# A change to a kernel

A Trainium2 kernel in raw Bass. Each change is traced through the code before it is run; then its result is given, and at the end why.

## The kernel

This version passes the check below. Parts that the changes do not touch are left out, as marked.

~~~python
import math
from contextlib import ExitStack
import numpy as np
import concourse.bass as bass
from concourse import mybir
TOKENS, CH, HEADS, HD = 4096, 128, 16, 8
P = 128
H = P // 2
TILES = TOKENS // P
SEQ = 1024
BATCH_TILES = SEQ // P
EPS = 1e-5
U = 4
EXPERTS, TOP, INNER, SHARED = 8, 2, 352, 176
IC = 3
SC = 2
SLOTS = 2 * P
REGION = TOKENS + SLOTS
SLOT_TILES = (TOP * TOKENS + EXPERTS * (SLOTS - 1)) // SLOTS
DUMMY = SLOT_TILES - TOP * TOKENS // SLOTS
ROW = 132
DEST, WEIGHT = 128, 129
R = 4
QUADS = TILES // R
XR, KR, TR, VR, GR, SR = 4, 4, 3, 5, 3, 3
LAST_STEP = TILES + 5
SPLIT_FROM = 10
FINALS, FT = 8, TILES // 8
SUMS_ON_DVE = 4
FINALS_ON_DVE = (6,)
YROWS = TOP * TOKENS + (EXPERTS + DUMMY) * SLOTS
FAR_BELOW = -3.0e38
def constants():
# ... lines 34 to 39 left out
    tab = lambda a: np.tile(a.reshape(BATCH_TILES, P, d).transpose(1, 0, 2), (1, TOKENS // SEQ, 1)).reshape(P, TILES * d)
# ... lines 41 to 44 left out
    parts = {"cos": tab(cos), "sin": tab(sin), "tri": tri, "own": own, "center": center, "identity": np.eye(P),
             "spread": (row[:, None] % 32) // HD == np.arange(4)[None, :],
             "countdown": np.tile(EXPERTS - np.arange(EXPERTS)[None, :], (P, 1)),
             "first": np.tile(np.arange(EXPERTS)[None, :] * REGION, (P, 1)),
             "row": np.arange(P)[:, None],
             "small": np.tile(np.array([[CH * EPS, EPS, -0.5]]), (P, 1))}
# ... lines 51 to 54 left out
def index_constants():
    p = np.arange(P)[:, None, None]
    pairs = (np.arange(TOP)[None, None, :] * TOKENS + np.arange(TILES)[None, :, None] + p * TILES).reshape(P, -1)
    return pairs.astype(np.int32)
def pad_rows():
    rows = np.zeros(((EXPERTS + DUMMY) * SLOTS, ROW), np.int32)
    rows[:, DEST] = TOP * TOKENS + np.arange(len(rows))
    return rows.view(np.float32)
def half_constants():
    r = np.arange(P)
    first = np.where(r[:, None] == 0, np.arange(EXPERTS)[None, :] * REGION, 0)
    return np.concatenate([r[:, None] < r[None, :], np.ones((P, P)), first], 1).astype(np.float16)
_, CONST_AT = constants()
CONST_W = sum(w for _, w in CONST_AT.values())
def build(nc, x, xT, Wqkv, Wg1T, Wg2, Wo, ln, gate_w, Wg, Wu, Wd, Sgu, Sd, consts, halves, indices, pads, out):
    f32, f16, i32, u32 = mybir.dt.float32, mybir.dt.float16, mybir.dt.int32, mybir.dt.uint32
    ALU, ACT, AX = mybir.AluOpType, mybir.ActivationFunctionType, mybir.AxisListType
    ctx = ExitStack()
    with ctx:
        sb = lambda n, s, d=f32: ctx.enter_context(nc.sbuf_tensor(n, s, d))
        ps = lambda n, s, d=f32: ctx.enter_context(nc.psum_tensor(n, s, d))
        sem = lambda n: ctx.enter_context(nc.semaphore(n))
        const_sb = sb("const_sb", [P, CONST_W])
        C = lambda k: const_sb[:, CONST_AT[k][0]:CONST_AT[k][0] + CONST_AT[k][1]]
# ... lines 79 to 93 left out
        router_w_hi = sb("router_w_hi", [P, EXPERTS], f16)
        router_w_lo = sb("router_w_lo", [P, EXPERTS], f16)
        silu_warm = sb("silu_warm", [P, 1])
        x_sb = sb("x_sb", [P, TILES, P])
        x1_rows = sb("x1_rows", [P, TILES, TOP, ROW])
        x1_halves = x1_rows[:, :, :, :].bitcast(f16)
        x1T = sb("x1T", [P, 2, TOKENS], f16)
        xT_ring = sb("xT_ring", [P, XR, P])
        qk = sb("qk", [P, KR, 2 * P])
        roped = sb("roped", [P, KR, 2 * P])
        turned_qk = sb("turned_qk", [P, 2, 2 * P])
        turns = sb("turns", [P, TR, 6 * P])
        v_rows = sb("v_rows", [P, KR, 2, P])
# ... lines 107 to 142 left out
        FFN_LOADS = 16 * (3 + 2 + IC)
# ... lines 144 to 173 left out
        rows = nc.dram_tensor("rows", [(EXPERTS + 1) * REGION, ROW], f32).ap()
        row_halves = rows.bitcast(f16)
        ydram = nc.dram_tensor("ydram", [YROWS, P], f32).ap()
# ... lines 177 to 185 left out
        logits_ps = b_p[:, 3 * P:3 * P + R * EXPERTS]
# ... lines 187 to 221 left out
        bank_p_written = sem("bank_p_written")
# ... lines 223 to 226 left out
        x_summed = sem("x_summed")
        x1_stats = sem("x1_stats")
        x1_moments = sem("x1_moments")
        x1_shift_done = sem("x1_shift_done")
        x1_done = sem("x1_done")
        x1_lo_done = sem("x1_lo_done")
        x1T_loaded = [sem(f"x1T_loaded{k}") for k in range(R)]
        rows_doubled = [sem(f"rows_doubled{k}") for k in range(2)]
        logits_read = sem("logits_read")
        marks_summed = sem("marks_summed")
        countdown_set = sem("countdown_set")
        route_step = sem("route_step")
        choice_marked = sem("choice_marked")
# ... lines 240 to 283 left out
        UPS_IN_STEPS, DOWNS_IN_STEPS = len(up_at), len(down_at)
        def tile(t):
            return 0 <= t < TILES
        def quad_routed(s):
            t = s - 5
            return t // R if tile(t) and t % R == R - 1 else None
        def rank_step(g):
            return R * g + R - 1 + 5 + (2 if g < QUADS - 1 else 1)
        def quad_ranked(s):
            return next((g for g in range(QUADS) if rank_step(g) == s), None)
        def quad_second(s):
            return quad_routed(s - 1) if quad_routed(s - 1) != QUADS - 1 and quad_routed(s) != QUADS - 1 else quad_routed(s)
        def summed(q, n):
            return x_sb[:, FT * q + n, :] if q < SUMS_ON_DVE else sum_banks[q][:, n * P:(n + 1) * P]
        def slot_steps(eng, body, n, after, peel):
            for i in range(peel):
                for j in range(U):
                    body(i, j)
            if peel < n // U:
                with eng.Fori(peel, n // U) as i:
                    for j in range(U):
                        body(i, j)
            for step in range(n // U * U, n + after):
                body(step // U, step % U)
        def exists(t, n=SLOT_TILES):
            return not isinstance(t, int) or 0 <= t < n
        def stage(i, j, lag):
            k = j + lag
            return exists(U * i + k), U * i + k, k % U, i + k // U
        @block.sync
        def _(sp):
# ... lines 315 to 321 left out
            for b in range(4):
                sp.dma_start(x_sb[:, 8 * b:8 * b + 8, :], x[SEQ * b:SEQ * (b + 1), :].rearrange("(t p) c -> p t c", p=P)).then_inc(x_loaded, 16)
            sp.dma_start(rows[EXPERTS * REGION:EXPERTS * REGION + DUMMY * SLOTS, :], pads[EXPERTS * SLOTS:, :]).then_inc(dummy_rows_stored, 16)
            w_down_chunks = w_down[:, :, :].rearrange("p e (c h) -> p e c h", c=IC)
# ... lines 326 to 335 left out
                    for c in range(IC):
                        n = min(P, INNER - c * P)
                        sp.dma_start(w_down_chunks[0:n, :, c, :], Wd[:, c * P:c * P + n, :].rearrange("e i h -> i e h")).then_inc(ffn_loaded, 16)
            def turn_x1(t):
                if not tile(t):
                    return
                sp.wait_ge(x1_lo_done, t + 1)
                sp.dma_start_transpose(x1T[:, :, t * P:(t + 1) * P], x1_halves[:, t, 0, 0:2 * P]).then_inc(x1T_loaded[t % R], 16)
                if t % R == R - 1:
                    quad = x1_halves[:, t + 1 - R:t + 1, :, 0:2 * P]
                    sp.dma_start(quad[:, :, 1, :], quad[:, :, 0, :]).then_inc(rows_doubled[t // R % 2], 16)
            for t in range(XR, TILES):
                sp.wait_ge(turned, t - XR + 1)
                sp.dma_start(xT_ring[:, t % XR, :], xT[:, t * P:(t + 1) * P]).then_inc(xT_loaded[t % XR], 16)
                if t % 2 == 0:
                    load_ffn(t // 2 - XR // 2)
                turn_x1(t - 7)
# ... lines 353 to 366 left out
            def load(i, j):
                t = U * i + j
                at = sp.value_load(tile_list[0:1, bass.ds(2 * t, 1)], min_val=0, max_val=EXPERTS * REGION + (DUMMY - 1) * SLOTS)
                at = sp.snap(at)
                if exists(t - U):
                    sp.wait_ge(expert_up_done[IC - 1], t - U + 1)
                    sp.wait_ge(table_loaded, 16)
                sp.dma_start_transpose(slots_T[:, j, :, :], row_halves[bass.ds(at, SLOTS), 0:2 * P]).then_inc(slots_loaded[j], 16)
                if exists(t - U):
                    sp.wait_ge(y_scattered[j], 32 * i)
                    sp.wait_ge(table_loaded, 16)
                sp.dma_start(slot_meta[:, j, :, :], rows[bass.ds(at, SLOTS), DEST:DEST + 2].rearrange("(b p) w -> p b w", p=P)).then_inc(meta_loaded[j], 16)
# ... lines 379 to 388 left out
            for q in range(FINALS):
# ... lines 390 to 392 left out
                else:
                    sp.wait_ge(normalised, FT * (q + 1 - on_dve))
                sp.dma_start(out[q * FT * P:(q + 1) * FT * P, :].rearrange("(t p) c -> p t c", p=P), x_sb[:, FT * q:FT * q + FT, :]).then_inc(out_stored, 16)
            sp.wait_ge(out_stored, 16 * FINALS)
            for k in range(U):
                sp.wait_ge(y_scattered[k], 32 * ((SLOT_TILES - k + U - 1) // U))
        @block.tensor
        def _(pe):
            pe.wait_ge(weights_loaded, 128)
            def proj(t):
                if not tile(t):
                    return
                pe.wait_ge(xT_loaded[t % XR], 16 * (t // XR + 1))
                if tile(t - 1):
                    pe.wait_ge(v_done, t)
                x_t = xT_ring[:, t % XR, :]
                nc.tensor.matmul(b_in[:, 0:3 * P], x_t, w_raw[:, :], start=True, stop=True).then_inc(projected, 1)
            def turn(t):
                if not tile(t):
                    return
                pe.wait_ge(roped_done, t + 1)
                if tile(t - 1):
                    pe.wait_ge(turns_copied, t); pe.wait_ge(gate_tanh_done, t)
                nc.tensor.matmul(gate_ps, w_gate[:, :], xT_ring[:, t % XR, :], start=True, stop=True)
                nc.tensor.transpose(b_turn[:, 0:P], roped[:, t % KR, P:2 * P], C("identity"))
                nc.tensor.transpose(b_turn[:, P:2 * P], roped[:, t % KR, 0:P], C("identity")).then_inc(turned, 1)
# ... lines 419 to 432 left out
            def products_of(t):
                if not tile(t):
                    return
                pe.wait_ge(v_done, t + 1)
                if tile(t - 1):
                    pe.wait_ge(products_masked, t)
                k = t % KR
                nc.tensor.matmul(products_ps, roped[:, k, P:2 * P], v_rows[:, k, :, :].rearrange("p a n -> p (a n)"), start=True, stop=True).then_inc(products_done, 1)
            def attend(t):
                if not tile(t):
# ... lines 443 to 456 left out
                            scores = masked_energies[:, t % 2, g, P * c + H * j:P * c + H * j + H]
                            mm = nc.tensor.matmul(outT[32 * g:32 * g + 32, H * c:H * c + H], v_spread[:, t % VR, c, 2 * g + j, :], scores,
                                                  start=False, stop=(j == 1), tile_position=(0, 32 * g), skip_group_check=True)
                mm.then_inc(attended, 1)
            def bank_p(s):
                routed = quad_routed(s - 1)
                if not (tile(s - 2) or tile(s - 5) or quad_ranked(s) is not None):
                    return
                if tile(s - 3):
                    pe.wait_ge(x_summed, s - 2)
                if routed is not None:
                    pe.wait_ge(logits_read, routed + 1)
                if quad_ranked(s - 1) is not None:
                    pe.wait_ge(rank_read, quad_ranked(s - 1) + 1)
                last = None
                if s == 5:
                    pe.wait_ge(setup_dve, 6)
                if tile(s - 5):
                    t = s - 5
                    pe.wait_ge(x1T_loaded[t % R], 16 * (t // R + 1))
                    o = logits_ps[:, (t % R) * EXPERTS:(t % R + 1) * EXPERTS]
                    xh, xl = x1T[:, 0, t * P:(t + 1) * P], x1T[:, 1, t * P:(t + 1) * P]
                    nc.tensor.matmul(o, xh, router_w_hi[:, :], start=True, stop=False)
                    nc.tensor.matmul(o, xl, router_w_hi[:, :], start=False, stop=False)
                    last = nc.tensor.matmul(o, xh, router_w_lo[:, :], start=False, stop=True)
                ranked = quad_ranked(s)
                if ranked is not None:
                    pe.wait_ge(choice_marked, ranked + 1)
                    if ranked:
                        pe.wait_ge(marks_summed, ranked)
                    marks = chosen[:, ranked % 2, 0:R, :].rearrange("p t e -> p (t e)")
                    earlier_marks = chosen[:, ranked % 2, R:, :].broadcast_to([P, R, EXPERTS])
                    nc.tensor.matmul(rank_ps, earlier_tokens, marks, start=True, stop=True)
                    for d in range(1, R):
                        nc.tensor.matmul(rank_ps[:, d * EXPERTS:], all_ones, marks[:, 0:(R - d) * EXPERTS], start=False, stop=True, skip_group_check=True)
                    ranks = rank_ps.rearrange("p (t e) -> p t e", e=EXPERTS)
                    nc.tensor.matmul(ranks, all_ones, first_places.unsqueeze(1).broadcast_to([P, R, EXPERTS]), start=False, stop=True, skip_group_check=True)
                    last = nc.tensor.matmul(ranks, all_ones, earlier_marks, start=False, stop=True, skip_group_check=True)
                    if ranked == QUADS - 1:
                        for t in range(R + 1):
                            nc.tensor.matmul(ends_ps, all_ones, chosen[:, ranked % 2, t, :], start=(t == 0), stop=False)
                        last = nc.tensor.matmul(ends_ps, all_ones, first_places, start=False, stop=True)
                if tile(s - 2):
                    pe.wait_ge(gated, s - 1)
                    last = nc.tensor.matmul(projected_out, gated_out[:, s % 2, :], rhs2[:, :], start=True, stop=True)
                last.then_inc(bank_p_written, 1)
            def shared_up(q):
                if q == 0:
                    pe.wait_ge(weights_hi_done, 1); pe.wait_ge(weights_lo_done, 1)
                    pe.wait_ge(weights_padded, 4); pe.wait_ge(ffn_loaded, FFN_LOADS)
                    pe.wait_ge(masked[0], TILES); pe.wait_ge(masked[1], TILES); pe.wait_ge(products_masked, TILES)
                for k in range(R):
                    pe.wait_ge(x1T_loaded[k], 16 * (q + 1))
                for c in range(SC):
                    if q:
                        pe.wait_ge(shared_hidden_done, 2 * q - 1 + c)
                    for gu in range(2):
                        bank = shared_up_banks[2 * gu + c]
                        w, wlo = shared_hi[:, gu, c * P:(c + 1) * P], shared_lo[:, gu, c * P:(c + 1) * P]
                        xh, xl = x1T[:, 0, q * 512:(q + 1) * 512], x1T[:, 1, q * 512:(q + 1) * 512]
                        nc.tensor.matmul(bank, w, xh, start=True, stop=False)
                        nc.tensor.matmul(bank, w, xl, start=False, stop=False)
                        nc.tensor.matmul(bank, wlo, xh, start=False, stop=True).then_inc(shared_up_done if gu else shared_gate_done, 1)
            def shared_down(q):
                k = q % 2
                if q == 0:
                    pe.wait_ge(gate_tanh_done, TILES); pe.wait_ge(turns_copied, TILES)
                if q == 1:
                    pe.wait_ge(gated, TILES)
                pe.wait_ge(shared_hidden_done, 2 * q + 2)
                if q >= 2:
# ... lines 528 to 536 left out
            nc.tensor.matmul(b_p[:, P:2 * P], g1T[:, :], g2[:, :], start=True, stop=True)
            nc.tensor.matmul(b_p[:, 2 * P:3 * P], ln_b_cols[:, :], wo[:, :], start=True, stop=True).then_inc(setup_products, 1)
            proj(1)
            pe.wait_ge(setup_act, 4)
# ... lines 541 to 557 left out
            def expert_of(t):
                return pe.value_load(tile_list[0:1, bass.ds(2 * t + 1, 1)], min_val=0, max_val=EXPERTS - 1)
# ... lines 560 to 586 left out
            pe.wait_ge(table_loaded, 16)
            pe.wait_ge(v_done, TILES)
            owner = [expert_of(0)] + [None] * (U - 1)
            shared_down(QUADS - 1)
# ... lines 591 to 593 left out
            def experts(i, j):
                t = U * i + j
                last_owner = owner[j - 1] if j else (expert_of(t - 1) if exists(t - 1) else None)
                if exists(t):
                    if not (isinstance(t, int) and t == 0):
                        owner[j] = expert_of(t)
                    up(i, j, owner[j])
                down(i, j, -1, last_owner)
            slot_steps(pe, experts, SLOT_TILES, 1, SLOT_TILES // U)
            def group(a, q):
                return a[:, FT * q:FT * q + FT, :].rearrange("p t c -> p (t c)")
# ... lines 605 to 608 left out
            for q in range(SUMS_ON_DVE, FINALS):
                pe.wait_ge(results_loaded[q], 32)
                nc.tensor.matmul(sum_banks[q], C("identity"), group(y0, q), start=False, stop=False, skip_group_check=True)
                nc.tensor.matmul(sum_banks[q], C("identity"), group(y1, q), start=False, stop=True, skip_group_check=True).then_inc(results_summed, 1)
        @block.scalar
        def _(act):
# ... lines 615 to 622 left out
            def silu_qk(t):
                act.wait_ge(projected, t + 1)
                if tile(t - KR):
                    act.wait_ge(cos_done, t - KR + 1); act.wait_ge(sin_done, t - KR + 1)
                nc.scalar.activation(qk[:, t % KR, :], b_in[:, 0:2 * P], ACT.Silu).then_inc(qk_silu_done, 1)
# ... lines 628 to 640 left out
            def queries_copy(t):
                if not tile(t):
                    return
                act.wait_ge(turned, t + 1)
                if tile(t - TR):
                    act.wait_ge(attended, t - TR + 1)
                for j in range(4):
                    nc.scalar.activation(turns[:, t % TR, j * P:(j + 1) * P], b_turn[:, P:2 * P], ACT.Copy, scale=C("spread")[:, j:j + 1])
            def keys_copy(t):
                if not tile(t):
                    return
                nc.scalar.activation(turns[:, t % TR, 4 * P:6 * P], b_turn[:, 0:2 * P], ACT.Copy).then_inc(turns_copied, 1)
                if tile(t - GR):
                    act.wait_ge(gated, t - GR + 1)
                nc.scalar.activation(gate_tanh[:, t % GR, :], gate_ps, ACT.Tanh, scale=0.5).then_inc(gate_tanh_done, 1)
            def squares(t):
                if not tile(t):
                    return
                if tile(t - 1):
                    act.wait_ge(squares_summed, t)
                if tile(t - 2):
                    act.wait_ge(var_eps_done, t - 1)
                nc.scalar.activation(squares_out[:, :], projected_out[:, 0:P], ACT.Square, accum_out=stat[:, t % 2, 0:1]).then_inc(squares_summed, 1)
            def normalise(t):
                if not tile(t):
                    return
                act.wait_ge(x1_shift_done, t + 1)
                for to in (x_sb[:, t, :], x1_halves[:, t, 0, 0:P]):
                    ins = nc.scalar.activation(to, x_plus[:, t % 2, :], ACT.Identity, scale=rstd[:, 1 - t % 2, 1:2], bias=x1_shift[:, t % 2:t % 2 + 1])
                ins.then_inc(x1_done, 1)
            def weigh(g):
                act.wait_ge(gap_done, g + 1)
                nc.scalar.activation(gap_tanh[:, :], gap[:, g % 2, :], ACT.Tanh, scale=0.5).then_inc(gap_tanh_done, 1)
                act.wait_ge(gap_tanh_done, g + 1)
                for c in range(TOP):
                    ins = nc.scalar.activation(x1_rows[:, R * g:R * g + R, c, WEIGHT:WEIGHT + 1], gap_tanh[:, :].unsqueeze(2), ACT.Copy,
                                               scale=(0.5, -0.5)[c], bias=0.5)
                ins.then_inc(weighed, 1)
            def split(e):
                if e < 0:
                    act.wait_ge(ffn_loaded, FFN_LOADS)
                    nc.scalar.activation(shared_hi[:, :, 0:SHARED], shared_staged[:, :, :], ACT.Copy).then_inc(weights_hi_done, 1)
                else:
                    nc.scalar.activation(w_hi[:, e, :, 0:INNER], ffn_staged[:, e, :, :], ACT.Copy).then_inc(weights_hi_done, 1)
            def shared(q):
                for c in range(SC):
                    act.wait_ge(shared_gate_done, 2 * q + c + 1)
                    if q >= 2:
                        act.wait_ge(shared_hidden_done, 2 * (q - 2) + c + 1)
                    elif q == 0 and c == 0:
                        act.wait_ge(attended, TILES)
                    nc.scalar.activation(shared_silu_T[:, q % 2, c, :], shared_up_banks[c], ACT.Silu).then_inc(shared_silu_done, 1)
            act.wait_ge(setup_pool, 4)
# ... lines 694 to 701 left out
            for s in range(LAST_STEP + 1):
                if tile(s - 2):
                    act.wait_ge(bank_p_written, s - 1)
                squares(s - 2)
                keys_copy(s)
# ... lines 707 to 719 left out
            def silu(i, j, c):
                t = U * i + j
                if exists(t - 2) and c == 0:
                    act.wait_ge(hidden_done, t - 1)
                act.wait_ge(expert_up_done[c], t + 1)
                nc.scalar.activation(silu_gate[:, j % 2, c, :], up_banks[j % 2][c][:, 0:SLOTS], ACT.Silu).then_inc(expert_silu_done[c], 1)
            def scale(i, j, lag):
                ok, t, k, r = stage(i, j, lag)
                if not ok:
                    return
                act.wait_ge(expert_y_done, t + 1); act.wait_ge(meta_loaded[k], 16 * (r + 1))
                if exists(t - U):
                    act.wait_ge(y_scattered[k], 32 * r)
                for b in range(2):
                    ins = nc.scalar.activation(scaled_y[:, k, b, :], y_ps[k % 2][:, b * P:(b + 1) * P], ACT.Copy, scale=slot_meta[:, k, b, 1:2])
                ins.then_inc(yscaled[k], 1)
            def experts(i, j):
                if exists(U * i + j):
                    for c in range(IC):
                        silu(i, j, c)
                scale(i, j, -1)
# ... lines 741 to 750 left out
        def _(dve):
# ... lines 752 to 756 left out
            def rope_cos(t):
                if not tile(t):
                    return
                dve.wait_ge(qk_silu_done, t + 1)
                if tile(t - KR):
                    dve.wait_ge(turned, t - KR + 1)
                    dve.wait_ge(products_done, t - KR + 1)
                cos = const_sb[:, CONST_AT["cos"][0] + t * HD:CONST_AT["cos"][0] + (t + 1) * HD].unsqueeze(1).broadcast_to([P, 2 * HEADS, HD])
                nc.vector.tensor_tensor(roped[:, t % KR, :].rearrange("p (h d) -> p h d", d=HD),
                                        qk[:, t % KR, :].rearrange("p (h d) -> p h d", d=HD), cos, ALU.mult).then_inc(cos_done, 1)
            def rope_add(t):
                if not tile(t):
                    return
                dve.wait_ge(cos_done, t + 1); dve.wait_ge(sin_done, t + 1)
                nc.vector.tensor_tensor(roped[:, t % KR, :], roped[:, t % KR, :], turned_qk[:, t % 2, :], ALU.add).then_inc(roped_done, 1)
            def mask(t, r):
                if not tile(t):
                    return
                dve.wait_ge(products_done if r else energies_done, t + 1)
                if tile(t - 2):
                    dve.wait_ge(attended, t - 1)
                tri = C("tri").unsqueeze(1).unsqueeze(1).broadcast_to([P, 2, 4, H])
                nc.vector.tensor_tensor(masked_energies[:, t % 2, 2 * r:2 * r + 2, :].rearrange("p c (b n) -> p c b n", n=H),
                                        b_es[:, 2 * r:2 * r + 2, 0:256].rearrange("p c (b n) -> p c b n", n=H), tri, ALU.mult).then_inc(masked[r], 1)
            def mask_products(t):
                if not tile(t):
                    return
                dve.wait_ge(products_done, t + 1)
                if tile(t - 2):
                    dve.wait_ge(attended, t - 1); dve.wait_ge(state_added, t - 1 - (t - 1) // BATCH_TILES)
                nc.vector.tensor_tensor(products[:, t % 2, :, :], products_ps.rearrange("p (a n) -> p a n", a=2),
                                        C("own").unsqueeze(1).broadcast_to([P, 2, P]), ALU.mult).then_inc(products_masked, 1)
            def gate(t):
                if not tile(t):
                    return
                dve.wait_ge(attended, t + 1); dve.wait_ge(gate_tanh_done, t + 1)
                if tile(t - 2):
                    dve.wait_ge(bank_p_written, t - 1)
                nc.vector.scalar_tensor_tensor(out=gated_out[:, t % 2, :], in0=gate_tanh[:, t % GR, :], scalar=1.0, in1=outT,
                                               op0=ALU.add, op1=ALU.mult).then_inc(gated, 1)
            def add_x(t):
                if not tile(t):
                    return
                if t % R == 0:
                    dve.wait_ge(x_biased, t // R + 1)
                dve.wait_ge(powers_done, t + 1)
                if tile(t - 2):
                    dve.wait_ge(x1_done, t - 1)
                nc.vector.scalar_tensor_tensor(out=x_plus[:, t % 2, :], in0=projected_out[:, P:2 * P], scalar=rstd[:, t % 2, 0:1], in1=x_sb[:, t, :],
                                               op0=ALU.mult, op1=ALU.add).then_inc(x_summed, 1)
            def x1_shifted(t):
                if not tile(t):
                    return
                dve.wait_ge(powers_done, t + 2); dve.wait_ge(x1_moments, t + 1)
                nc.vector.scalar_tensor_tensor(out=x1_shift[:, t % 2:t % 2 + 1], in0=stat[:, 1 - t % 2, 1:2], scalar=-1.0, in1=rstd[:, 1 - t % 2, 1:2],
                                               op0=ALU.mult, op1=ALU.mult).then_inc(x1_shift_done, 1)
            def x_stats(t):
                if not tile(t):
                    return
                dve.wait_ge(x_summed, t + 1)
                nc.vector.bn_stats(moment_parts[:, t % 2, :], x_plus[:, t % 2, :]).then_inc(x1_stats, 1)
            def x_moments(t):
                if not tile(t):
                    return
                dve.wait_ge(x1_stats, t + 1)
                nc.vector.bn_aggr(stat[:, 1 - t % 2, 1:3], moment_parts[:, t % 2, :]).then_inc(x1_moments, 1)
            def rows_lo(t):
                if not tile(t):
                    return
                dve.wait_ge(x1_done, t + 1)
                nc.vector.tensor_tensor(x1_halves[:, t, 0, P:2 * P], x_sb[:, t, :], x1_halves[:, t, 0, 0:P], ALU.subtract).then_inc(x1_lo_done, 1)
            link = [0]
            def route(ins):
                link[0] += 1
                ins.then_inc(route_step, 1)
                dve.wait_ge(route_step, link[0])
            wide = lambda a: a.unsqueeze(2).broadcast_to([P, R, EXPERTS])
            countdown = countdown_ps.unsqueeze(1).broadcast_to([P, R, EXPERTS])
            logits = logits_ps.rearrange("p (t e) -> p t e", e=EXPERTS)
            def choose_first(g):
                dve.wait_ge(bank_p_written, R * g + R - 1 + 5 - 1)
                route(nc.vector.tensor_reduce(top_logits[:, 0, :], logits, AX.X, ALU.max))
                route(nc.vector.tensor_tensor(is_top[:, :, :], logits, wide(top_logits[:, 0, :]), ALU.is_equal))
                route(nc.vector.tensor_tensor(is_top[:, :, :], is_top[:, :, :], countdown, ALU.mult))
                route(nc.vector.tensor_reduce(top_score[:, :], is_top[:, :, :], AX.X, ALU.max))
                route(nc.vector.tensor_tensor(one_hot[:, g % 2, 0, :, :], countdown, wide(top_score[:, :]), ALU.is_equal))
                nc.vector.scalar_tensor_tensor(out=rest_logits[:, :, :], in0=one_hot[:, g % 2, 0, :, :], scalar=FAR_BELOW, in1=logits,
                                               op0=ALU.mult, op1=ALU.add).then_inc(logits_read, 1)
            def choose_second(g):
                dve.wait_ge(logits_read, g + 1)
                route(nc.vector.tensor_reduce(top_logits[:, 1, :], rest_logits[:, :, :], AX.X, ALU.max))
                route(nc.vector.tensor_tensor(is_top[:, :, :], rest_logits[:, :, :], wide(top_logits[:, 1, :]), ALU.is_equal))
                route(nc.vector.tensor_tensor(is_top[:, :, :], is_top[:, :, :], countdown, ALU.mult))
                route(nc.vector.tensor_reduce(top_score[:, :], is_top[:, :, :], AX.X, ALU.max))
                route(nc.vector.tensor_tensor(one_hot[:, g % 2, 1, :, :], countdown, wide(top_score[:, :]), ALU.is_equal))
            def mark(g):
                nc.vector.tensor_tensor(chosen[:, g % 2, 0:R, :], one_hot[:, g % 2, 0, :, :], one_hot[:, g % 2, 1, :, :], ALU.add).then_inc(choice_marked, 1)
                if g >= 2:
                    dve.wait_ge(gap_tanh_done, g - 1)
                nc.vector.tensor_tensor(gap[:, g % 2, :], top_logits[:, 0, :], top_logits[:, 1, :], ALU.subtract).then_inc(gap_done, 1)
                if g < QUADS - 1:
                    dve.wait_ge(choice_marked, g + 1)
                    with nc.allow_low_precision("whole numbers up to 32, exact in either type"):
                        nc.vector.tensor_reduce(chosen[:, 1 - g % 2, R, :], chosen[:, g % 2, :, :].rearrange("p t e -> p e t"), AX.X, ALU.add).then_inc(marks_summed, 1)
            def locate(g):
                dve.wait_ge(bank_p_written, rank_step(g) - 1)
                nc.vector.tensor_tensor(picked_places[:, :, :, :], one_hot[:, g % 2, :, :, :],
                                        rank_ps.rearrange("p (t e) -> p t e", e=EXPERTS).unsqueeze(1).broadcast_to([P, TOP, R, EXPERTS]),
                                        ALU.mult).then_inc(rank_read, 1)
                dve.wait_ge(rank_read, g + 1)
                with nc.allow_low_precision("whole numbers below 2^24, exact in either type"):
                    nc.vector.tensor_reduce(place[:, g, :, :], picked_places[:, :, :, :], AX.X, ALU.add).then_inc(placed, 1)
            def shared_add(q):
                dve.wait_ge(shared_y_done, q + 1); dve.wait_ge(x1_done, R * q + R)
                nc.vector.tensor_tensor(x_sb[:, R * q:R * q + R, :], shared_y[q % 2].rearrange("p (t c) -> p t c", t=R), x_sb[:, R * q:R * q + R, :],
                                        ALU.add).then_inc(shared_added, 1)
            def shared_hidden(q):
                if q == 0:
                    dve.wait_ge(attended, TILES)
                for c in range(SC):
                    dve.wait_ge(shared_up_done, 2 * q + c + 1); dve.wait_ge(shared_silu_done, 2 * q + c + 1)
                    if q >= 2 and c == 0:
                        dve.wait_ge(shared_y_done, q - 1)
                    nc.vector.tensor_tensor(shared_hidden_T[:, q % 2, c, :], shared_silu_T[:, q % 2, c, :],
                                            shared_up_banks[2 + c], ALU.mult).then_inc(shared_hidden_done, 1)
            def split_lo(e):
                dve.wait_ge(weights_hi_done, e + 2)
                if e < 0:
                    nc.vector.tensor_tensor(shared_lo[:, :, 0:SHARED], shared_staged[:, :, :], shared_hi[:, :, 0:SHARED], ALU.subtract).then_inc(weights_lo_done, 1)
                else:
                    nc.vector.tensor_tensor(w_lo[:, e, :, 0:INNER], ffn_staged[:, e, :, :], w_hi[:, e, :, 0:INNER], ALU.subtract).then_inc(weights_lo_done, 1)
            table_link = [0]
            def table():
                def chain(ins):
                    table_link[0] += 1
                    ins.then_inc(table_step, 1)
                    dve.wait_ge(table_step, table_link[0])
                dve.wait_ge(bank_p_written, LAST_STEP - 1)
                chain(nc.vector.tensor_copy(base[:, :], ends_ps))
                nc.vector.tensor_copy(ends[:, :], base[:, :]).then_inc(table_made, 1)
                chain(nc.vector.tensor_tensor(pair_counts[:, :], base[:, :], C("first"), ALU.subtract))
                chain(nc.vector.tensor_scalar(counts_up[:, :], pair_counts[:, :], float(SLOTS - 1), None, ALU.add))
                chain(nc.vector.tensor_scalar(tiles_int[:, :], counts_up[:, :], SLOTS.bit_length() - 1, None, ALU.logical_shift_right))
                chain(nc.vector.tensor_copy(tile_sums[0][:, :], tiles_int[:, :]))
# ... lines 901 to 921 left out
            nc.vector.tensor_copy(countdown_ps, C("countdown")).then_inc(countdown_set, 1)
            nc.vector.tensor_copy(router_w_hi[:, :], router_w[:, :]).then_inc(setup_dve, 1)
            dve.wait_ge(setup_dve, 4); dve.wait_ge(countdown_set, 1)
            nc.vector.tensor_tensor(router_w_lo[:, :], router_w[:, :], router_w_hi[:, :], ALU.subtract).then_inc(setup_dve, 1)
            nc.vector.memset(chosen[:, :, :, :], 0.0).then_inc(setup_dve, 1)
            nc.vector.memset(w_hi_rows[:, :, INNER:], 0.0).then_inc(weights_padded, 1)
# ... lines 928 to 930 left out
            dve.wait_ge(indices_loaded, 16); dve.wait_ge(setup_pool, 4)
            nc.vector.tensor_copy(x1_rows[:, :, :, DEST:DEST + 1].bitcast(i32), destinations[:, :].rearrange("p (t c) -> p t c", c=TOP).unsqueeze(3)).then_inc(destinations_set, 1)
            for s in range(LAST_STEP + 1):
                for r in range(2):
# ... lines 935 to 938 left out
                if quad_ranked(s) is not None or quad_routed(s) is not None or quad_second(s) is not None:
                    dve.wait_ge(squares_summed, min(s - 1, TILES))
                if quad_ranked(s) is not None:
                    locate(quad_ranked(s))
# ... lines 943 to 968 left out
            def hidden(i, j, c):
                t = U * i + j
                dve.wait_ge(expert_silu_done[c], t + 1)
                if c == 0 and exists(t - 2):
                    dve.wait_ge(expert_y_done, t - 1)
                ins = nc.vector.tensor_tensor(hidden_T[:, j % 2, c, :], silu_gate[:, j % 2, c, :], up_banks[j % 2][c][:, SLOTS:], ALU.mult)
                if c == IC - 1:
                    ins.then_inc(hidden_done, 1)
            shared_add(QUADS - 1)
            def experts(i, j):
                for c in range(IC):
                    hidden(i, j, c)
            slot_steps(dve, experts, SLOT_TILES, 0, 2)
            def final_scale(q):
                cols = slice(FT * q, FT * q + FT)
                dve.wait_ge(final_recip, q + 1)
                if q not in FINALS_ON_DVE:
                    nc.vector.scalar_tensor_tensor(out=final_shift[:, cols], in0=final_mean_var[:, cols, 0], scalar=-1.0, in1=final_inverse[:, cols],
                                                   op0=ALU.mult, op1=ALU.mult).then_inc(final_rstd, 1)
                    return
                for n in range(FT):
                    t = FT * q + n
                    nc.vector.tensor_scalar(x_sb[:, t, :], summed(q, n), final_mean_var[:, t, 0:1], final_inverse[:, t:t + 1],
                                            ALU.subtract, ALU.mult).then_inc(normalised_by_dve, 1)
            for q in range(FINALS):
                if q < SUMS_ON_DVE:
                    a, b = FT * q, FT * (q + 1)
                    dve.wait_ge(results_loaded[q], 32)
                    nc.vector.tensor_tensor(x_sb[:, a:b, :], x_sb[:, a:b, :], y0[:, a:b, :], ALU.add).then_inc(first_added, 1)
                    dve.wait_ge(first_added, q + 1)
                    nc.vector.tensor_tensor(x_sb[:, a:b, :], x_sb[:, a:b, :], y1[:, a:b, :], ALU.add).then_inc(second_added, 1)
                    dve.wait_ge(second_added, q + 1)
                else:
# ... lines 1002 to 1012 left out
        def _(pool):
# ... lines 1014 to 1018 left out
            nc.gpsimd.memset(x1_rows[:, :, :, P:], 0.0).then_inc(setup_pool, 1)
            pool.wait_ge(weights_loaded, 128)
            def rope_sin(t):
                if not tile(t):
                    return
                pool.wait_ge(qk_silu_done, t + 1)
                if tile(t - 2):
                    pool.wait_ge(roped_done, t - 1)
                sin = const_sb[:, CONST_AT["sin"][0] + t * HD:CONST_AT["sin"][0] + (t + 1) * HD].rearrange("p (s d) -> p s d", s=2)
                sin = sin.unsqueeze(1).broadcast_to([P, 2 * HEADS, 2, HD // 2])
                swapped = bass.AP(qk, offset=(t % KR) * 2 * P + HD // 2, ap=[[KR * 2 * P, P], [HD, 2 * HEADS], [-(HD // 2), 2], [1, HD // 2]])
                nc.gpsimd.tensor_tensor(turned_qk[:, t % 2, :].rearrange("p (h s d) -> p h s d", s=2, d=HD // 2), swapped, sin, ALU.mult).then_inc(sin_done, 1)
            def add_state(t):
                if not tile(t) or (t + 1) % BATCH_TILES == 0:
                    return
                pool.wait_ge(products_masked, t + 1)
                if tile(t + 1 - SR):
                    pool.wait_ge(attended, t + 2 - SR)
                to = states[:, (t + 1) % SR, :]
                if t % BATCH_TILES == 0:
                    nc.gpsimd.tensor_copy(to, products[:, t % 2, 0, :]).then_inc(state_added, 1)
                else:
                    pool.wait_ge(state_added, t - t // BATCH_TILES)
                    nc.gpsimd.tensor_tensor(to, states[:, t % SR, :], products[:, t % 2, 0, :], ALU.add).then_inc(state_added, 1)
            def powers(s):
                if not (tile(s - 2) or tile(s - 3)):
                    return
                if tile(s - 2):
                    pool.wait_ge(squares_summed, s - 1)
                if tile(s - 3):
                    pool.wait_ge(x1_moments, s - 2)
                if tile(s - 5):
                    pool.wait_ge(x1_done, s - 4)
                small = C("small")
                nc.gpsimd.tensor_tensor(var_eps[:, :], bass.AP(stat, offset=3 * (s % 2), ap=[[6, P], [2, 2]]), small[:, 0:2], ALU.add).then_inc(var_eps_done, 1)
                pool.wait_ge(var_eps_done, s - 1)
                nc.gpsimd.tensor_tensor(rstd[:, s % 2, :], var_eps[:, :], small[:, 2:3].broadcast_to([P, 2]), ALU.pow).then_inc(powers_done, 1)
            def scatter(t, c):
                if t % R == 0 and c == 1:
                    pool.wait_ge(rows_doubled[t // R % 2], 16 * (t // R // 2 + 1))
                if t % R == 0 and c == 0:
                    pool.wait_ge(placed, t // R + 1); pool.wait_ge(weighed, t // R + 1); pool.wait_ge(destinations_set, 1)
                    pool.wait_ge(x1_lo_done, t + R)
                nc.gpsimd.indirect_dma_start(out=rows, out_offset=bass.IndirectOffsetOnAxis(ap=place[:, t // R, c, t % R:t % R + 1], axis=0),
                                             in_=x1_rows[:, t, c, :], in_offset=None).then_inc(rows_scattered[t % R], 16)
            def bias(g):
                if g == 0:
                    pool.wait_ge(x_loaded, 64); pool.wait_ge(setup_act, 4)
                xq = x_sb[:, R * g:R * g + R, :]
                nc.gpsimd.tensor_tensor(xq, xq, bias_row[:, :].unsqueeze(1).broadcast_to([P, R, P]), ALU.add).then_inc(x_biased, 1)
# ... lines 1069 to 1086 left out
            def scatter_results(j, n):
                pool.wait_ge(table_made, 1); pool.wait_ge(yscaled[j], n)
                for b in range(2):
                    nc.gpsimd.indirect_dma_start(out=ydram, out_offset=bass.IndirectOffsetOnAxis(ap=slot_meta[:, j, b, 0:1].bitcast(u32), axis=0),
                                                 in_=scaled_y[:, j, b, :], in_offset=None).then_inc(y_scattered[j], 16)
# ... lines 1092 to 1097 left out
            for q in range(FINALS):
                cols = slice(FT * q, FT * q + FT)
                pool.wait_ge(final_moments, FT * (q + 1))
                nc.gpsimd.tensor_tensor(final_var[:, cols], final_mean_var[:, cols, 1],
                                        small[:, 1:2].broadcast_to([P, FT]), ALU.add).then_inc(final_var_eps, 1)
                pool.wait_ge(final_var_eps, q + 1)
                nc.gpsimd.tensor_tensor(final_inverse[:, cols], final_var[:, cols], small[:, 2:3].broadcast_to([P, FT]), ALU.pow).then_inc(final_recip, 1)
def kernel(**inputs):
# ... lines 1106 to 1119 left out
    for name, array in data.items():
        array = _np.ascontiguousarray(array)
        arrays["in_" + name] = array
        args[name] = nc.dram_tensor("in_" + name, array.shape, _mybir.dt.from_np(array.dtype), kind="ExternalInput").ap()
    out = nc.dram_tensor("out_0", (TOKENS, CH), _mybir.dt.float32, kind="ExternalOutput").ap()
# ... lines 1125 to 1128 left out
~~~

## The check

Each version is built for the chip and then run in the instruction-level simulator with its race detector on. The run must end, and the outputs must be finite and agree with the reference within bounds. A version can fail by a data race, a semaphore race, a deadlock, NaN or inf, wrong values, a read of memory that it has not written, or a refusal by the build. The simulator fills memory that was never written with NaN and refuses most reads of bytes that still belong to an earlier tile.

## Change 1, to the kernel above

~~~diff
--- before.py
+++ after.py
@@ -97,7 +97,8 @@
         x_sb = sb("x_sb", [P, TILES, P])
         x1_rows = sb("x1_rows", [P, TILES, TOP, ROW])
         x1_halves = x1_rows[:, :, :, :].bitcast(f16)
-        x1T = sb("x1T", [P, 2, TOKENS], f16)
+        x1T = sb("x1T", [P, TILES, 2, P], f16)
+        x1_quad = sb("x1_quad", [P, 2, R, 2, P], f16)
         xT_ring = sb("xT_ring", [P, XR, P])
         qk = sb("qk", [P, KR, 2 * P])
         roped = sb("roped", [P, KR, 2 * P])
@@ -230,7 +231,7 @@
         x1_shift_done = sem("x1_shift_done")
         x1_done = sem("x1_done")
         x1_lo_done = sem("x1_lo_done")
-        x1T_loaded = [sem(f"x1T_loaded{k}") for k in range(R)]
+        x1T_loaded = [sem(f"x1T_loaded{k}") for k in range(2)]
         rows_doubled = [sem(f"rows_doubled{k}") for k in range(2)]
         logits_read = sem("logits_read")
         marks_summed = sem("marks_summed")
@@ -293,6 +294,10 @@
             return next((g for g in range(QUADS) if rank_step(g) == s), None)
         def quad_second(s):
             return quad_routed(s - 1) if quad_routed(s - 1) != QUADS - 1 and quad_routed(s) != QUADS - 1 else quad_routed(s)
+        def uses_bank_p(s):
+            return tile(s - 2) or quad_routed(s) is not None or quad_ranked(s) is not None
+        def bank_ps_by(s):
+            return sum(uses_bank_p(k) for k in range(s + 1))
         def summed(q, n):
             return x_sb[:, FT * q + n, :] if q < SUMS_ON_DVE else sum_banks[q][:, n * P:(n + 1) * P]
         def slot_steps(eng, body, n, after, peel):
@@ -339,11 +344,13 @@
             def turn_x1(t):
                 if not tile(t):
                     return
-                sp.wait_ge(x1_lo_done, t + 1)
-                sp.dma_start_transpose(x1T[:, :, t * P:(t + 1) * P], x1_halves[:, t, 0, 0:2 * P]).then_inc(x1T_loaded[t % R], 16)
                 if t % R == R - 1:
-                    quad = x1_halves[:, t + 1 - R:t + 1, :, 0:2 * P]
-                    sp.dma_start(quad[:, :, 1, :], quad[:, :, 0, :]).then_inc(rows_doubled[t // R % 2], 16)
+                    g = t // R
+                    sp.wait_ge(x1_lo_done, t + 1)
+                    both = x1_quad[:, g % 2, :, :, :].rearrange("p t a n -> p t (a n)")
+                    sp.dma_start_transpose(x1T[:, R * g:R * g + R, :, :].rearrange("p t a n -> p (t a) n"), both.rearrange("p t n -> p (t n)")).then_inc(x1T_loaded[g % 2], 16)
+                    for c in range(TOP):
+                        sp.dma_start(x1_halves[:, R * g:R * g + R, c, 0:2 * P], both).then_inc(rows_doubled[g % 2], 16)
             for t in range(XR, TILES):
                 sp.wait_ge(turned, t - XR + 1)
                 sp.dma_start(xT_ring[:, t % XR, :], xT[:, t * P:(t + 1) * P]).then_inc(xT_loaded[t % XR], 16)
@@ -460,7 +467,7 @@
                 mm.then_inc(attended, 1)
             def bank_p(s):
                 routed = quad_routed(s - 1)
-                if not (tile(s - 2) or tile(s - 5) or quad_ranked(s) is not None):
+                if not uses_bank_p(s):
                     return
                 if tile(s - 3):
                     pe.wait_ge(x_summed, s - 2)
@@ -471,14 +478,15 @@
                 last = None
                 if s == 5:
                     pe.wait_ge(setup_dve, 6)
-                if tile(s - 5):
-                    t = s - 5
-                    pe.wait_ge(x1T_loaded[t % R], 16 * (t // R + 1))
-                    o = logits_ps[:, (t % R) * EXPERTS:(t % R + 1) * EXPERTS]
-                    xh, xl = x1T[:, 0, t * P:(t + 1) * P], x1T[:, 1, t * P:(t + 1) * P]
-                    nc.tensor.matmul(o, xh, router_w_hi[:, :], start=True, stop=False)
-                    nc.tensor.matmul(o, xl, router_w_hi[:, :], start=False, stop=False)
-                    last = nc.tensor.matmul(o, xh, router_w_lo[:, :], start=False, stop=True)
+                if quad_routed(s) is not None:
+                    g = quad_routed(s)
+                    pe.wait_ge(x1T_loaded[g % 2], 16 * (g // 2 + 1))
+                    for t in range(R * g, R * g + R):
+                        o = logits_ps[:, (t % R) * EXPERTS:(t % R + 1) * EXPERTS]
+                        xh, xl = x1T[:, t, 0, :], x1T[:, t, 1, :]
+                        nc.tensor.matmul(o, xh, router_w_hi[:, :], start=True, stop=False)
+                        nc.tensor.matmul(o, xl, router_w_hi[:, :], start=False, stop=False)
+                        last = nc.tensor.matmul(o, xh, router_w_lo[:, :], start=False, stop=True)
                 ranked = quad_ranked(s)
                 if ranked is not None:
                     pe.wait_ge(choice_marked, ranked + 1)
@@ -505,15 +513,14 @@
                     pe.wait_ge(weights_hi_done, 1); pe.wait_ge(weights_lo_done, 1)
                     pe.wait_ge(weights_padded, 4); pe.wait_ge(ffn_loaded, FFN_LOADS)
                     pe.wait_ge(masked[0], TILES); pe.wait_ge(masked[1], TILES); pe.wait_ge(products_masked, TILES)
-                for k in range(R):
-                    pe.wait_ge(x1T_loaded[k], 16 * (q + 1))
+                pe.wait_ge(x1T_loaded[q % 2], 16 * (q // 2 + 1))
                 for c in range(SC):
                     if q:
                         pe.wait_ge(shared_hidden_done, 2 * q - 1 + c)
                     for gu in range(2):
                         bank = shared_up_banks[2 * gu + c]
                         w, wlo = shared_hi[:, gu, c * P:(c + 1) * P], shared_lo[:, gu, c * P:(c + 1) * P]
-                        xh, xl = x1T[:, 0, q * 512:(q + 1) * 512], x1T[:, 1, q * 512:(q + 1) * 512]
+                        xh, xl = x1T[:, R * q:R * q + R, 0, :], x1T[:, R * q:R * q + R, 1, :]
                         nc.tensor.matmul(bank, w, xh, start=True, stop=False)
                         nc.tensor.matmul(bank, w, xl, start=False, stop=False)
                         nc.tensor.matmul(bank, wlo, xh, start=False, stop=True).then_inc(shared_up_done if gu else shared_gate_done, 1)
@@ -665,7 +672,10 @@
                 if not tile(t):
                     return
                 act.wait_ge(x1_shift_done, t + 1)
-                for to in (x_sb[:, t, :], x1_halves[:, t, 0, 0:P]):
+                if t % R == 0 and t >= 2 * R:
+                    act.wait_ge(x1T_loaded[t // R % 2], 16 * (t // R // 2))
+                    act.wait_ge(rows_doubled[t // R % 2], 32 * (t // R // 2))
+                for to in (x_sb[:, t, :], x1_quad[:, t // R % 2, t % R, 0, :]):
                     ins = nc.scalar.activation(to, x_plus[:, t % 2, :], ACT.Identity, scale=rstd[:, 1 - t % 2, 1:2], bias=x1_shift[:, t % 2:t % 2 + 1])
                 ins.then_inc(x1_done, 1)
             def weigh(g):
@@ -824,7 +834,7 @@
                 if not tile(t):
                     return
                 dve.wait_ge(x1_done, t + 1)
-                nc.vector.tensor_tensor(x1_halves[:, t, 0, P:2 * P], x_sb[:, t, :], x1_halves[:, t, 0, 0:P], ALU.subtract).then_inc(x1_lo_done, 1)
+                nc.vector.tensor_tensor(x1_quad[:, t // R % 2, t % R, 1, :], x_sb[:, t, :], x1_quad[:, t // R % 2, t % R, 0, :], ALU.subtract).then_inc(x1_lo_done, 1)
             link = [0]
             def route(ins):
                 link[0] += 1
@@ -834,7 +844,7 @@
             countdown = countdown_ps.unsqueeze(1).broadcast_to([P, R, EXPERTS])
             logits = logits_ps.rearrange("p (t e) -> p t e", e=EXPERTS)
             def choose_first(g):
-                dve.wait_ge(bank_p_written, R * g + R - 1 + 5 - 1)
+                dve.wait_ge(bank_p_written, bank_ps_by(R * g + R - 1 + 5))
                 route(nc.vector.tensor_reduce(top_logits[:, 0, :], logits, AX.X, ALU.max))
                 route(nc.vector.tensor_tensor(is_top[:, :, :], logits, wide(top_logits[:, 0, :]), ALU.is_equal))
                 route(nc.vector.tensor_tensor(is_top[:, :, :], is_top[:, :, :], countdown, ALU.mult))
@@ -859,7 +869,7 @@
                     with nc.allow_low_precision("whole numbers up to 32, exact in either type"):
                         nc.vector.tensor_reduce(chosen[:, 1 - g % 2, R, :], chosen[:, g % 2, :, :].rearrange("p t e -> p e t"), AX.X, ALU.add).then_inc(marks_summed, 1)
             def locate(g):
-                dve.wait_ge(bank_p_written, rank_step(g) - 1)
+                dve.wait_ge(bank_p_written, bank_ps_by(rank_step(g)))
                 nc.vector.tensor_tensor(picked_places[:, :, :, :], one_hot[:, g % 2, :, :, :],
                                         rank_ps.rearrange("p (t e) -> p t e", e=EXPERTS).unsqueeze(1).broadcast_to([P, TOP, R, EXPERTS]),
                                         ALU.mult).then_inc(rank_read, 1)
@@ -891,7 +901,7 @@
                     table_link[0] += 1
                     ins.then_inc(table_step, 1)
                     dve.wait_ge(table_step, table_link[0])
-                dve.wait_ge(bank_p_written, LAST_STEP - 1)
+                dve.wait_ge(bank_p_written, bank_ps_by(LAST_STEP))
                 chain(nc.vector.tensor_copy(base[:, :], ends_ps))
                 nc.vector.tensor_copy(ends[:, :], base[:, :]).then_inc(table_made, 1)
                 chain(nc.vector.tensor_tensor(pair_counts[:, :], base[:, :], C("first"), ALU.subtract))
@@ -1054,11 +1064,9 @@
                 pool.wait_ge(var_eps_done, s - 1)
                 nc.gpsimd.tensor_tensor(rstd[:, s % 2, :], var_eps[:, :], small[:, 2:3].broadcast_to([P, 2]), ALU.pow).then_inc(powers_done, 1)
             def scatter(t, c):
-                if t % R == 0 and c == 1:
-                    pool.wait_ge(rows_doubled[t // R % 2], 16 * (t // R // 2 + 1))
                 if t % R == 0 and c == 0:
                     pool.wait_ge(placed, t // R + 1); pool.wait_ge(weighed, t // R + 1); pool.wait_ge(destinations_set, 1)
-                    pool.wait_ge(x1_lo_done, t + R)
+                    pool.wait_ge(rows_doubled[t // R % 2], 32 * (t // R // 2 + 1))
                 nc.gpsimd.indirect_dma_start(out=rows, out_offset=bass.IndirectOffsetOnAxis(ap=place[:, t // R, c, t % R:t % R + 1], axis=0),
                                              in_=x1_rows[:, t, c, :], in_offset=None).then_inc(rows_scattered[t % R], 16)
             def bias(g):
~~~

### Trace

1. The diff, in order.
- `x1T` becomes [P, TILES, 2, P] f16 (same bytes). `x1_quad` [P, 2, R, 2, P] f16 is new: 2·4·2·128·2 = 4096 bytes per partition.
- `x1T_loaded` shrinks from four semaphores to two, indexed by quad parity.
- `uses_bank_p` and `bank_ps_by` count the steps in which PE touches bank p.
- `turn_x1`: one transpose per quad, then two copies of the quad into `x1_rows`, each +16 on `rows_doubled[g % 2]`.
- `bank_p`: early return by `uses_bank_p`; a quad's twelve router matmuls move to the step of its last tile.
- `shared_up`: one wait, and the operands `x1T[:, R*q:R*q+R, 0/1, :]`.
- `normalise` writes its f16 half to `x1_quad`, with two new waits per quad from quad 2.
- `rows_lo` works in `x1_quad`.
- `choose_first`, `locate` and `table` use new counts of `bank_p_written`.
- `scatter` waits for 32 per quad on `rows_doubled`, and drops the `x1_lo_done` wait and the c=1 wait.

2. Space. Growth is 4 KiB per partition, and several allocations are left out, so no total can be formed. Nothing printed shows an overflow.

3. Transpose layout. The source is [P, 1024], columns ordered (t, a, n). The destination is [P, 8, P], blocks ordered (t a). The passing call turned [P, 256] into [P, 2, P], so block b gets columns 128b..128b+127. For g=1, t=5, a=1, block 3 is columns 384..511 and lands at `x1T[:, 5, 1, :]`, which `bank_p` reads as `xl`. The operand is 2-byte, on SP, into SBUF, with 128 partitions. The Trainium skill's DMA page permits that and asks that transposing streams not overlap. Every printed transpose is issued by SP, so there is one stream.

4. Who writes the rows? The copies fill `x1_halves[:, 4g:4g+4, c, 0:2*P]`, bytes 0..511 of each row, for c=0 and 1. Bytes from 512 on come from the pool memset, the DEST copy and `weigh`, all disjoint from the copies' bytes. `scatter` reads all 132 words after `rows_doubled[g % 2] >= 32*(g//2+1)`. Both copies follow SP's `x1_lo_done >= 4g+4`, so the removed wait is implied. The c=0 wait precedes c=1 work as `placed` already requires. Closed.

5. Can the parity semaphores be met by the wrong increments? Quad 0's copies give 0→32, quad 2's 32→64. Quad 2's copies need `x1_lo_done >= 12`, which needs `x1_done` of tile 8. ACT reaches tile 8 only past `rows_doubled[0] >= 32` and `x1T_loaded[0] >= 16`. So no quad 2 increment fills the count for quad 0. Middle: g=5 asks 16·2 and 32·2, which are quads 1 and 3. Last: g=7 asks 48 and 96, which are quads 1, 3 and 5. Waiting only for the full sum suits DMAs sharing a semaphore, whose partial values the Trainium skill's DMA page warns about.

6. Reuse of `x1_quad`. ACT's write of tile 8 into slot (0,0) follows all three DMA reads of quad 0, by those waits. DVE's `rows_lo(0)` read precedes the transpose through `x1_lo_done`. DVE's later low-half write follows `x1_done`, hence ACT's waits. The transpose reads high halves ACT wrote before DVE's wait on `x1_done`. Ordered in both directions.

7. Deadlock? SP calls `turn_x1(3)` at loop t=10, after `turned >= 7`; PE's `bank_p(8)` wants quad 0. The old tile-3 wait met the same place. ACT's new wait at tile 8 needs quad 0's DMAs, which need tiles 0..3 and, before them on SP, `turned >= 7`. At tile 28 it needs quad 5, issued at loop t=30 after `turned >= 27` and `x1_lo_done >= 24`; neither depends on tile 28 being normalised. `turn_x1` for 25..31 falls in left-out lines. No cycle in the printed lines.

8. Counts. Steps 2..33 all satisfy `tile(s-2)`: 32 increments. `rank_step(6)` = 34, the last routing is step 36, `rank_step(7)` = 37; step 35 is now skipped. So `bank_ps_by` gives 33 at 34, 34 at 36 and 35 at 37. ACT's `bank_p_written, s - 1` runs only to s=33, value 32, and `gate` to 30: both agree. `locate(6)` asks 33, `choose_first(7)` 34, `table` 35, matching the increments. Step 5 still runs, so `setup_dve, 6` stays in force.

9. The skipped step carried a wait. Old `bank_p(35)` had `quad_ranked(34)` = 6 and waited `rank_read >= 7`. Now step 35 returns first, and step 36 tests `quad_ranked(35)`, which is None. Can PE write logits at step 36 while DVE reads `rank_ps` in `locate(6)`, if both share bank p? The Trainium skill's PSUM page makes such an overlap a collision even at disjoint columns. Step 36 waits `x1T_loaded[1] >= 64`, so quad 7's transpose, so `x1_lo_done >= 32`, so DVE's `rows_lo(31)`. `locate(6)` itself contains `dve.wait_ge(rank_read, g + 1)`, so any DVE instruction after it is ordered behind that read.

10. Does `rows_lo(31)` come after `locate(6)` on DVE? `locate(6)` runs at DVE step 34, near the top of the body. `rows_lo(31)` needs `normalise(31)`, then `x1_shifted(31)`, then `powers_done >= 33`, which is `powers(34)`. That pipeline puts it at the end of step 34 or at 35. The exact call sits in lines left out; only a placement in the four lines before `locate` would break the order. The printed dependencies favour order. Step 37 waits `logits_read >= 8`, which follows on DVE.

11. Other bank-p neighbours. At step 9 PE waits `logits_read >= 1`; `x_summed` covers ACT's `squares` and DVE's `add_x` through step 34. The twelve matmuls form four groups, each finished before the next `start=True`, so clearing bits harms no open group.

12. `shared_up` operands. `x1T[:, R*q:R*q+R, 0, :]` is [P, 4, 128] with stride 256 elements: 512 columns in tile order, all in each partition, against a 512-column bank. The element order is right. The Trainium skill does not say whether a 2-D output with a 3-D moving operand is refused; the count agrees. The wait `16*(q//2+1)` covers quad q.

13. Weighing. No printed line yields a certain fault. The riskiest access is the step-36 write to bank p after the lost `rank_read` wait; `pe.wait_ge(x1T_loaded[g % 2], 16 * (g // 2 + 1))` closes it through `rows_lo(31)`. The residue is that order in unprinted lines, the operand shape and the space. The forecast is a pass.

Verdict before the run: it passes the check (chance of passing: 77 in 100).

### Result

The version passed the check. It also gave the right result on a Trainium2 chip.

## Why change 1 passed

A near version deadlocked:

~~~text
DeadlockException: Deadlock detected!
simulate(): machine quiescent with 20 timeline(s) still parked — deadlock:
  core 0 I-10683: parked on SemWait { wait: SyncWait { sync_type: semaphore, id: 151, ant_name: Some("placed"), wait_mode: sem_ge_imm, wait_value: Some(8), wait_reg: None }, receive_overhead_ns: 8 }
  core 0 I-165: parked on SemWait { wait: SyncWait { sync_type: semaphore, id: 154, ant_name: Some("table_made"), wait_mode: sem_ge_imm, wait_value: Some(1), wait_reg: None }, receive_overhead_ns: 0 }
[cut]
~~~

From that version to this one:

~~~diff
--- before.py
+++ after.py
@@ -295,4 +295,8 @@
         def quad_second(s):
             return quad_routed(s - 1) if quad_routed(s - 1) != QUADS - 1 and quad_routed(s) != QUADS - 1 else quad_routed(s)
+        def uses_bank_p(s):
+            return tile(s - 2) or quad_routed(s) is not None or quad_ranked(s) is not None
+        def bank_ps_by(s):
+            return sum(uses_bank_p(k) for k in range(s + 1))
         def summed(q, n):
             return x_sb[:, FT * q + n, :] if q < SUMS_ON_DVE else sum_banks[q][:, n * P:(n + 1) * P]
@@ -464,5 +468,5 @@
             def bank_p(s):
                 routed = quad_routed(s - 1)
-                if not (tile(s - 2) or quad_routed(s) is not None or quad_ranked(s) is not None):
+                if not uses_bank_p(s):
                     return
                 if tile(s - 3):
@@ -841,5 +845,5 @@
             logits = logits_ps.rearrange("p (t e) -> p t e", e=EXPERTS)
             def choose_first(g):
-                dve.wait_ge(bank_p_written, R * g + R - 1 + 5 - 1)
+                dve.wait_ge(bank_p_written, bank_ps_by(R * g + R - 1 + 5))
                 route(nc.vector.tensor_reduce(top_logits[:, 0, :], logits, AX.X, ALU.max))
                 route(nc.vector.tensor_tensor(is_top[:, :, :], logits, wide(top_logits[:, 0, :]), ALU.is_equal))
@@ -866,5 +870,5 @@
                         nc.vector.tensor_reduce(chosen[:, 1 - g % 2, R, :], chosen[:, g % 2, :, :].rearrange("p t e -> p e t"), AX.X, ALU.add).then_inc(marks_summed, 1)
             def locate(g):
-                dve.wait_ge(bank_p_written, rank_step(g) - 1)
+                dve.wait_ge(bank_p_written, bank_ps_by(rank_step(g)))
                 nc.vector.tensor_tensor(picked_places[:, :, :, :], one_hot[:, g % 2, :, :, :],
                                         rank_ps.rearrange("p (t e) -> p t e", e=EXPERTS).unsqueeze(1).broadcast_to([P, TOP, R, EXPERTS]),
@@ -898,5 +902,5 @@
                     ins.then_inc(table_step, 1)
                     dve.wait_ge(table_step, table_link[0])
-                dve.wait_ge(bank_p_written, LAST_STEP - 1)
+                dve.wait_ge(bank_p_written, bank_ps_by(LAST_STEP))
                 chain(nc.vector.tensor_copy(base[:, :], ends_ps))
                 nc.vector.tensor_copy(ends[:, :], base[:, :]).then_inc(table_made, 1)
~~~

The easiest place to break is the count on `bank_p_written`. The change makes PE skip step 35: `uses_bank_p(35)` is false because `tile(33)` fails and no quad is routed or ranked there. The passing kernel's `tile(s - 5)` kept step 35, so its increments ran over steps 2 to 37, 36 in all. Now there are 35: steps 2 to 34 give 33, step 36 gives 34, step 37 gives 35.

The line that keeps this right is `dve.wait_ge(bank_p_written, bank_ps_by(R * g + R - 1 + 5))`. For quad 7 it asks 34, which step 36 supplies. `locate(7)` and `table` ask 35, which step 37 supplies.

The near version skipped the same step but kept `R * g + R - 1 + 5 - 1`, which asks 35 for quad 7. That increment belongs to step 37, where PE must first pass its waits for `logits_read` at 8 and `choice_marked` at 8. DVE gives the one with the last instruction of `choose_first(7)` and the other only after it. The two wait on each other. `locate(7)` and `LAST_STEP - 1` would each ask 36, which never comes. The message fits: `placed` parked at 8 and `table_made` at 1 both lie downstream. The DVE wait is not among the printed lines, so `choose_first(7)` as the first blocked wait is likely. The deciding rule, that a wait passes only once the increments issued have reached its value, comes from the code.

The trace in hindsight. The forecast was right. Step 8 decided it: its counts 33, 34 and 35 recount correctly, and it saw that step 35 is skipped, the fact behind the near version's deadlock.



Step 10 rested on left-out lines for where `rows_lo(31)` is issued, so the ordering in step 9 and the closing in step 13 rest on them too. Its "only a placement in the four lines before `locate`" is narrower than the printed lines support, since they do not exclude a call in an earlier DVE step. Steps 2, 7 and 12 also left doubts: unseen allocations, the late `turn_x1` calls, and the operand shape in `shared_up`. The simulator result settles the build, the space, the operand shape and the absence of a deadlock. Its race detector reported no overlap for the dropped `rank_read` wait. On the chip, the correct result is a separate observation; it does not prove the unprinted order.

To carry over. When a change makes an engine skip some steps of a loop that increments a semaphore, recount every wait whose value was a formula of the step number, especially for the last quad, where skipped steps lie before the wait.
